# A change to a kernel

A Trainium2 kernel in raw Bass. Each change is traced through the code before it is run; then its result is given, and at the end why.

## The inputs

From the reference program:

~~~python
kernel_name = 'mk_xattn_ffn_d2_seqx_r4_2d2a1c'
~~~

The reference program's inputs, by name, type and shape:

~~~text
x: float32 [8, 256, 256]
ctx_1024: float32 [8, 256, 256]
L0_xattn_igate_w: float32 [8, 768]
L0_xattn_igate_b: float32 [8]
L0_xattn_fgate_w: float32 [8, 768]
L0_xattn_fgate_b: float32 [8]
L0_xattn_norm_w: float32 [256]
L0_ffn_Wg: float32 [256, 32]
L0_ffn_W1: float32 [32, 256, 128]
L0_ffn_W2: float32 [32, 128, 256]
L0_ffn_W3: float32 [32, 256, 128]
L0_ffn_Ws1: float32 [256, 256]
L0_ffn_Ws2: float32 [256, 256]
L0_ffn_Ws3: float32 [256, 256]
L1_xattn_pe: float32 [512, 64]
L1_xattn_W_in: float32 [256, 256]
L1_xattn_b_in: float32 [256]
L1_xattn_g_ln: float32 [256]
L1_xattn_beta_ln: float32 [256]
L1_xattn_Wp1: float32 [64, 320]
L1_xattn_bp1: float32 [320]
L1_xattn_Wp2: float32 [320, 256]
L1_xattn_bp2: float32 [256]
L1_xattn_a: float32 [1]
L1_xattn_g1: float32 [256]
L1_xattn_be1: float32 [256]
L1_xattn_W1a: float32 [256, 512]
L1_xattn_b1a: float32 [512]
L1_xattn_W1b: float32 [512, 256]
L1_xattn_b1b: float32 [256]
L1_xattn_g2: float32 [256]
L1_xattn_be2: float32 [256]
L1_xattn_W2a: float32 [256, 512]
L1_xattn_b2a: float32 [512]
L1_xattn_W2b: float32 [512, 256]
L1_xattn_b2b: float32 [256]
L1_ffn_w_router: float32 [256, 8]
L1_ffn_w_gating: float32 [256, 8]
L1_ffn_w_gate: float32 [8, 256, 1024]
L1_ffn_w_up: float32 [8, 256, 1024]
L1_ffn_w_down: float32 [8, 1024, 256]
~~~

## The kernel

This version passes the check below. Parts that the changes do not touch are left out, as marked.

~~~python
import concourse.bass as bass
from concourse import mybir
from contextlib import ExitStack
F32 = mybir.dt.float32
F32R = mybir.dt.float32r
BF16 = mybir.dt.bfloat16
U32 = mybir.dt.uint32
I32 = mybir.dt.int32
ALU = mybir.AluOpType
ACT = mybir.ActivationFunctionType
AXX = mybir.AxisListType.X
P = 128
B, SEQ, D = 8, 256, 256
NT = B * SEQ // P
NH, DH = 8, 32
E0, TOPK = 32, 4
# ... lines 17 to 27 stand in the diff
TILES = B * SEQ * TOPK // P + E0
PAIRS = TILES // 2
# ... lines 30 to 42 left out
def build(nc, dram, out_d):
    ctx = ExitStack()
    with ctx:
# ... lines 46 to 48 left out
        start, end = {}, {}
        def at(name, shape, dt=F32, off=None):
            n = 2 if dt == BF16 else 4
            for s in shape[1:]:
                n *= s
            n = (n + 63) // 64 * 64
            if off is None:
                off = top[0]
                top[0] += n
            start[name], end[name] = off, off + n
            return nc.alloc_sbuf_tensor_at(name, shape, dt, offset=off)
        x = at("x", [P, NT, D])
        dcw = at("dcw", [P, NT, D])
        ya = at("ya", [P, NT, D])
        xn = at("xn", [P, NT, D])
        xTH = at("xTH", [P, 2, NT * P], F32R)
        xTL = at("xTL", [P, 2, NT * P], F32R)
        wS = at("wS", [P, 2, UW])
# ... lines 67 to 102 left out
        etf = at("etf", [1, 2, TILES])
# ... lines 104 to 108 left out
        wg0H = at("wg0H", [P, 2, E0], F32R)
        wg0L = at("wg0L", [P, 2, E0], F32R)
# ... lines 111 to 124 stand in the diff
        alog = at("alog", [P, 1])
        ea = at("ea", [P, 1])
        nl = at("nl", [P, 4])
# ... lines 128 to 142 stand in the diff
        r3 = at("r3", [P, 256], F32, end["r2"])
        rF = at("rF", [P, 256], F32, end["r3"])
# ... lines 145 to 151 stand in the diff
        xnB = at("xnB", [P, 4, D], F32, end["xnA"])
        xnL = at("xnL", [P, 4, D], F32, end["xnB"])
        rawA = at("rawA", [P, 2, 2, BLK], F32, start["xTL"])
        fH = at("fH", [P, 2, 2, BLK], F32R, start["eS"])
# ... lines 156 to 188 left out
        FW = at("FW", [P, 4, 4, P], F32, start["wH"] + 4 * UW)
        ut = at("ut", [P, 2, 2, NH], F32, start["tF"])
# ... lines 191 to 193 left out
        FZ = at("FZ", [P, 6, P], F32, end["kc"])
        tc = at("tc", [P, 16], F32, end["FZ"])
        ended = at("ended", [P, E0], F32, end["tc"])
        sixths = at("sixths", [P, 5], F32, end["ended"])
        Win = at("Win", [P, 2, D], F32, end["FW"])
        peT = at("peT", [64, 512], F32, end["Win"])
        Wp1 = at("Wp1", [64, 320], F32, end["peT"])
# ... lines 201 to 208 stand in the diff
        PR = at("PR", [P, 512], F32, end["tv"])
        PI = at("PI", [P, 512], F32, end["PR"])
# ... lines 211 to 216 stand in the diff
            return ctx.enter_context(nc.semaphore(name))
        ident_loaded = sem("ident_loaded")
        gw_loaded = sem("gw_loaded")
        x_loaded = [sem("x0_loaded"), sem("x1_loaded")]
        ctx_loaded = sem("ctx_loaded")
        const_loaded = sem("const_loaded")
        conv_loaded = sem("conv_loaded")
# ... lines 224 to 229 left out
        dve_step = sem("dve_step")
        pool_step = sem("pool_step")
# ... lines 232 to 238 stand in the diff
        gates_done = sem("gates_done")
        gates_copied = sem("gates_copied")
        negabs_done = sem("negabs_done")
        softplus_done = sem("softplus_done")
        logf_done = sem("logf_done")
        logf_moved = sem("logf_moved")
# ... lines 245 to 263 stand in the diff
        ones_set = sem("ones_set")
        z_scaled = sem("z_scaled")
# ... lines 266 to 302 left out
        scaled = {k: sem("scaled" + k) for k in "ABL"}
# ... lines 304 to 309 stand in the diff
        slots_done = sem("slots_done")
        table_done = sem("table_done")
        zero_done = sem("zero_done")
        zeros_stored = sem("zeros_stored")
        scattered = sem("scattered")
        estage_loaded = [sem(f"estage{i}_loaded") for i in range(3)]
        ew_high = sem("ew_high")
        ew_ready = sem("ew_ready")
        tile_loaded = [sem(f"tile{i}_loaded") for i in range(4)]
        tile_stored = [sem(f"tile{i}_stored") for i in range(4)]
# ... lines 320 to 343 left out
        def wait(eng, s, value):
            if not (isinstance(value, int) and value <= 0):
                eng.wait_ge(s, value)
        def wait_low(eng, value):
            if not isinstance(value, int) or value > U8:
                eng.wait_ge(h_low, value - U8)
            elif value > 0:
# ... lines 351 to 356 stand in the diff
            i = n % YG
            return yg[:, i, :, :] if i < 4 else ya[:, 4 * i - 8:4 * i - 4, :]
# ... lines 359 to 362 left out
        def _(sp):
            xv = dram["x"].rearrange("b (h p) d -> p (b h) d", p=P)
            cv = dram["ctx"].rearrange("b (h p) d -> p (b h) d", p=P)
            sp.dma_start(ident[:, :], dram["ident"]).then_inc(ident_loaded, 16)
            sp.dma_start(cx[:, :, :], cv).then_inc(ctx_loaded, 16)
            for i in range(2):
                sp.dma_start(x[:, 8 * i:8 * i + 8, :], xv[:, 8 * i:8 * i + 8, :]).then_inc(x_loaded[i], 16)
            sp.dma_start(bcv[:, :, :], dram["bcv"]).then_inc(const_loaded, 16)
# ... lines 371 to 384 stand in the diff
            sp.wait_ge(zeros_stored, 16 * (TILES * D // UW))
            sp.wait_ge(filter_moved, 1)
            sp.wait_ge(up_done, 8)
            for i in range(2):
                sp.dma_start(rawA[:, i, :, :], dram["wab"][i].rearrange("p (a c) -> p a c", c=BLK)).then_inc(first_loaded, 16)
            for e in range(E0):
                wait(sp, ew_ready, e - 2)
                sp.dma_start(eS[:, e % 3, :], dram["wr"][e]).then_inc(estage_loaded[e % 3], 16)
            sp.wait_ge(tile_done, TILES + 1)
            for i in range(2):
                sp.dma_start(blocks(wS, 1 - i, True), dram["wab"][2 + i].rearrange("p (a c) -> p a c", c=BLK)).then_inc(stage_loaded[1 - i], 16)
            sp.wait_ge(bias_moved, 1)
# ... lines 397 to 400 left out
            for g in range(4):
                sp.wait_ge(evac_done, 4 * (M_L1 + 4 * N_L1) - 16 + 4 * (g + 1))
                sp.dma_start(ov[:, 4 * g:4 * g + 4, :], x[:, 4 * g:4 * g + 4, :]).then_inc(out_stored, 16)
            sp.wait_ge(out_stored, 64)
        @block.vector
        def _(dve):
            steps = [0]
            def link(ins):
                steps[0] += 1
                ins.then_inc(dve_step, 1)
                dve.wait_ge(dve_step, steps[0])
# ... lines 412 to 432 left out
            def row_scales(groups):
                r = slice(4 * groups[0], 4 * groups[-1] + 4)
# ... lines 435 to 437 left out
            for k, v in enumerate((-0.5, 1.0 / DH, EPS, 1e-6, -1.0)):
                dve.memset(kc[:, k:k + 1], v)
            link(dve.memset(ones[:, :], 1.0))
# ... lines 441 to 448 stand in the diff
                    statistics(x, g)
# ... lines 450 to 452 left out
            widen(range(4))
# ... lines 454 to 461 stand in the diff
            link(dve.scalar_tensor_tensor(r1[64:, :], rg[64:, :], 0.0, r3[64:, :], ALU.min, ALU.subtract))
            dve.tensor_tensor_scan(rF[64:, :], ones[64:, :], r1[64:, :], 0.0, ALU.mult, ALU.add).then_inc(logf_done, 1)
            dve.wait_ge(logf_moved, 1)
            link(dve.tensor_tensor(AE[0:64, :], rg[0:64, :], rF[0:64, :], ALU.subtract))
            link(dve.tensor_tensor_scan(rM[0:64, :], AE[0:64, :], AE[0:64, :], -3.0e38, ALU.max, ALU.max))
# ... lines 467 to 475 stand in the diff
                link(dve.tensor_tensor(wg0L[:, :, :], wg0[:, :, :], f32(wg0H[:, :, :]), ALU.subtract))
                link(dve.tensor_copy(wg1H[:, :, :], wg1[:, :, :]))
                dve.tensor_tensor(wg1L[:, :, :], wg1[:, :, :], f32(wg1H[:, :, :]), ALU.subtract).then_inc(gate_split, 1)
                low = cmp8[0:2, :, :].rearrange("p e j -> p (e j)")
                link(dve.tensor_copy(zHL[:, :], bcv[0:2, 3, :]))
                link(dve.tensor_tensor(low, bcv[0:2, 3, :], f32(zHL[:, :]), ALU.subtract))
# ... lines 482 to 487 left out
            def constant(k, shape):
                c = kc[:, k:k + 1]
# ... lines 490 to 521 stand in the diff
                p2 = ps[:, 6:8, :].rearrange("p a (c d) -> p (a c) d", d=D)
                link(dve.tensor_tensor(wf[:, :, :], p2, bcv[:, 6:7, :].to_broadcast([P, 4, D]), ALU.add))
# ... lines 524 to 526 left out
            for i in range(B * NH):
                dve.wait_ge(qk_done, i + 1)
                dve.wait_ge(decay_done, i + 1)
                wait(dve, pv_done, i - 2)
# ... lines 531 to 540 stand in the diff
                    if i % 8 < 7:
                        for n in range(first + 2 * (i % 8 - 5), first + 2 * (i % 8 - 4)):
                            last = dve.bn_stats(st[:, n, :], x[:, n, :])
                    else:
                        for n in range(first, first + 4):
                            last = dve.bn_aggr(mv[:, n, :], st[:, n, :])
                    link(last)
            def turned_high_low(g):
                for c in range(2):
                    j = 2 * g + c
                    dve.wait_ge(xT_copied, j + 1)
# ... lines 552 to 574 stand in the diff
            link(dve.tensor_tensor(x[:, 12:16, :], x[:, 12:16, :], h4, ALU.add))
# ... lines 576 to 613 left out
            dve.tensor_tensor(sc0[:, :, :], lg, bc(m1, E0), ALU.subtract).then_inc(shifted_done, 1)
# ... lines 615 to 669 left out
            def table(part):
                if part == 0:
                    dve.wait_ge(rows_turned, 1)
                    dve.tensor_copy(etf[:, :, :], ps[0:1, 7, 0:2 * P].rearrange("p (a c) -> p a c", c=P)[:, :, 0:TILES]).then_inc(rows_read, 1)
# ... lines 674 to 1019 left out
            def expert_low(it, local):
                n, b = it * 16 + (8 * U_L1 + local), local % 2
                dve.wait_ge(h_high, n + 1 - PLAIN)
                dve.tensor_tensor(hL[:, b, :], hF[:, b, :], f32(hH[:, b, :]), ALU.subtract).then_inc(h_low, 1)
# ... lines 1024 to 1050 left out
            for part in range(13, 16):
                mixed(N_L1 // 2 - 1, part // 2, part % 2)
        @block.scalar
        def _(act):
            act.dma_start(gwt[:, :, :], dram["gw"]).then_inc(gw_loaded, 16)
            for t, n in ((gbias, "gbias"), (maskT, "maskT"), (cols, "cols"), (iot, "iot"), (tilen, "tilen"), (tri, "tri"), (wg0, "wg0"),
                         (wg1, "wg1"), (alog, "alog"), (nl, "nl")):
                act.dma_start(t[tuple(slice(None) for _ in t.shape)], dram[n]).then_inc(const_loaded, 16)
            def mix_copy(j, dst):
# ... lines 1060 to 1065 stand in the diff
            act.wait_ge(const_loaded, 11 * 16)
            act.activation(ea[:, :], gbias[:, :], ACT.Exp)
            act.wait_ge(gates_done, 1)
            act.activation(rg[:, :], ps[:, 4, 0:256], ACT.Identity, bias=gbias[:, :]).then_inc(gates_copied, 1)
            act.wait_ge(negabs_done, 1)
            act.activation(r2[64:, :], r1[64:, :], ACT.Exp).then_inc(softplus_done, 1)
            act.wait_ge(softplus_done, 1)
            act.activation(r3[64:, :], r2[64:, :], ACT.Ln, bias=1.0).then_inc(softplus_done, 1)
            act.wait_ge(logf_done, 1)
            act.activation(rF[0:64, :], rF[64:, :], ACT.Copy).then_inc(logf_moved, 1)
            act.activation(ea[:, :], gbias[:, :], ACT.Exp)
            act.wait_ge(rowsT_done, 1)
            rT = ps[:, 5, 0:256].rearrange("p (h r) -> p h r", h=2)
            act.activation(aT[:, :, :], rT[:, :, 0:64], ACT.Copy)
# ... lines 1080 to 1089 stand in the diff
                act.wait_ge(rows_scaled, g // 2 + 1)
                for n in range(4 * g, 4 * g + 4):
                    act.activation(xn[:, n, :], x[:, n, :], ACT.Identity, scale=rs[:, n:n + 1], bias=sd[:, n:n + 1]).then_inc(rows_normed, 1)
            def turned_rows(g):
                for c in range(2):
                    j = 2 * g + c
                    act.wait_ge(xT_done, j + 1)
                    act.activation(xTH[:, c, g * 512:(g + 1) * 512], ps[:, TURNED[j % 4], :], ACT.Identity).then_inc(xT_copied, 1)
# ... lines 1098 to 1101 left out
                act.wait_ge(zlin_done, b + 1)
                act.activation(zn[:, b, :, :].rearrange("p r d -> p (r d)"), ps[:, (2, 5)[b % 2] if b else 4, :], ACT.Copy).then_inc(zlin_copied, 1)
# ... lines 1104 to 1115 stand in the diff
            act.wait_ge(pos1_done, 1)
            for k in range(3):
                rows = P if k < 2 else 64
                last = act.activation(h1T[0:rows, k, :], ps[0:rows, k, :], ACT.Silu, bias=cols[0:rows, 16 + k:17 + k])
            last.then_inc(pos1_silu, 1)
            turned_rows(0)
            act.activation(ea[:, :], alog[:, :], ACT.Exp).then_inc(window_done, 1)
            act.wait_ge(window_done, 1)
            act.activation(wnd[:, :], nl[:, :], ACT.Exp, scale=ea[:, :]).then_inc(window_done, 1)
# ... lines 1125 to 1135 left out
            def split_high(u, slot, loaded, plain=False):
                act.wait_ge(stage_loaded[slot], loaded)
                wait(act, down_done, (u - 1) * 8)
                act.activation(blocks(wH, slot, plain), blocks(wS, slot, plain), ACT.Copy).then_inc(w_high, 1)
# ... lines 1140 to 1144 left out
            act.activation(sc0[:, :, :], sc0[:, :, :], ACT.Exp).then_inc(exp_done, 1)
# ... lines 1146 to 1152 left out
            for i in range(8):
                silu(i, i % 2, 0)
                if 3 <= i < 7:
                    act.wait_ge(z_scaled, 1)
                    for n in range(4 * i - 12, 4 * i - 8):
                        act.activation(zt[:, n, :], zt[:, n, :], ACT.Identity, scale=rs[:, n:n + 1], bias=sd[:, n:n + 1]).then_inc(z_normed, 1)
# ... lines 1159 to 1232 left out
            def normalise(kind, g):
                src, dst = {"A": (x, xnA), "B": (ya, xnB), "L": (x, xnL)}[kind]
# ... lines 1235 to 1238 left out
                for t in range(4):
                    n = 4 * g + t
                    act.activation(dst[:, t, :], src[:, n, :], ACT.Identity, scale=scl[:, j, n:n + 1],
                                   bias=ofs[:, j, n:n + 1]).then_inc(normed[kind], 1)
# ... lines 1243 to 1247 left out
            def ffn_silu(kind, g, c):
# ... lines 1249 to 1254 left out
                act.activation(hH[:, n % 2, :], ps[:, n % 2, :], ACT.Silu, bias=cb[:, col:col + 1]).then_inc(silu_done, 1)
# ... lines 1256 to 1263 left out
            act.wait_ge(tile_done, TILES + 1)
# ... lines 1265 to 1269 left out
            def exponentials(first, count, shifts):
                s1 = sc0[:, first:first + count, 0:16]
                act.wait_ge(shifted_done, 1 + shifts)
                act.activation(s1, s1, ACT.Exp).then_inc(exp_done, 1)
# ... lines 1274 to 1351 left out
        def _(pool):
            steps = [0]
            def link(ins):
                steps[0] += 1
                ins.then_inc(pool_step, 1)
                pool.wait_ge(pool_step, steps[0])
            pool.memset(eS[:, 0:2, :], 0.0).then_inc(zero_done, 1)
            link(pool.memset(zcol[:, :], 0.0))
            pool.wait_ge(ident_loaded, 16)
            pool.tensor_copy(idb[:, :], ident[:, :])
            pool.tensor_tensor(id2[:, :], ident[:, 0:64], ident[:, 64:128], ALU.add).then_inc(id2_done, 1)
            link(pool.memset(gateW[:, :, :, :], 0.0))
            pool.wait_ge(gw_loaded, 16)
            link(pool.tensor_tensor(gwt[:, 2:4, :], gwt[:, 2:4, :], gwt[:, 4:6, :], ALU.add))
            for b in range(B):
# ... lines 1367 to 1382 stand in the diff
                hc = hC[:, b, :].rearrange("p (g d) -> p g d", d=DH)
                pool.wait_ge(head_var, b + 1)
                v = var[:, b, :, :].rearrange("p s h -> p (s h)")
                link(pool.tensor_tensor(rstd[:, b, :, :].rearrange("p s h -> p (s h)"), v, kc[:, 0:1].to_broadcast([P, 2 * NH]), ALU.pow))
                link(pool.tensor_tensor(hc, hc, rows_of(rstd[:, b, :, :]), ALU.mult))
                h2 = hC[:, b, :].rearrange("p (s d) -> p s d", s=2)
# ... lines 1389 to 1406 stand in the diff
                                   ALU.subtract).then_inc(w_low, 1)
            def low(n, b):
                pool.wait_ge(h_high, n + 1)
                pool.tensor_tensor(hL[:, b, :], hF[:, b, :], f32(hH[:, b, :]), ALU.subtract).then_inc(h_low, 1)
            def split_expert(e):
                high, low_ = eHL[:, SLOT[e % RING], 0, :], eHL[:, SLOT[e % RING], 1, :]
                if e >= RING:
                    pool.wait_ge(tile_done, pool.value_load(ptab[0:1, e - RING:e - RING + 1], min_val=1, max_val=TILES + 1))
                pool.wait_ge(estage_loaded[e % 3], e // 3 * 16 + 16)
                pool.tensor_tensor(high, eS[:, e % 3, :], zcol[:, :].to_broadcast([P, EW]), ALU.add).then_inc(ew_high, 1)
                pool.wait_ge(ew_high, e + 1)
                pool.tensor_tensor(low_, eS[:, e % 3, :], f32(high), ALU.subtract).then_inc(ew_ready, 1)
            pool.wait_ge(probs_done, 1)
            pool.wait_ge(w_high, 1)
            pool.tensor_tensor(sL[:, :], sS[:, :], f32(sH[:, :]), ALU.subtract).then_inc(w_low, 1)
            pool.wait_ge(zeros_stored, 16 * (TILES * D // UW))
            def scatter(count):
                for _ in range(count):
# ... lines 1425 to 1427 left out
                    pool.indirect_dma_start(xs_d, bass.IndirectOffsetOnAxis(ap=idS[:, n, k:k + 1], axis=0), xn[:, n, :], None,
                                            bounds_check=TILES * P - 1, oob_is_err=False).then_inc(scattered, 16)
# ... lines 1430 to 1433 left out
            def affine(g):
# ... lines 1435 to 1437 left out
                pool.tensor_tensor(t, t, bcv[:, 5:6, :].to_broadcast([P, 4, D]), ALU.add).then_inc(z_second, 1)
# ... lines 1439 to 1454 left out
            def gather(n):
# ... lines 1456 to 1458 left out
                for k in range(TOPK):
                    pool.indirect_dma_start(slot_rows(n)[:, k, :], None, ys_d, bass.IndirectOffsetOnAxis(ap=idG[:, n, k:k + 1], axis=0),
                                            bounds_check=TILES * P - 1, oob_is_err=False).then_inc(gathered[n % YG], 16)
            def add_residual(g):
                pool.wait_ge(scaled["B"], g + 1)
                t = x[:, 4 * g:4 * g + 4, :]
                pool.tensor_tensor(t, t, ya[:, 4 * g:4 * g + 4, :], ALU.add).then_inc(residual_added, 1)
# ... lines 1466 to 1479 left out
        def _(pe):
# ... lines 1481 to 1483 left out
            def mix_turned(src, j):
                g, c = j % 8 // 2, j % 2
                wait(pe, mixT_copied, j - 3)
                for t in range(4):
                    last = pe.transpose(ps[:, j % 4, t * P:(t + 1) * P], src[:, 4 * g + t, c * P:(c + 1) * P], ident[:, :])
                last.then_inc(mixT_done, 1)
# ... lines 1490 to 1495 left out
            pe.wait_ge(ctx_loaded, 16)
# ... lines 1497 to 1499 left out
            pe.wait_ge(mixT_copied, 8)
            for b in range(B):
                gates(kT, b, 2)
            for g in range(5):
# ... lines 1504 to 1507 left out
                if g > 0:
                    pe.wait_ge(mixT_copied, 8 + 2 * g)
                    gates(qT, 2 * g - 2, 0)
                    last = gates(qT, 2 * g - 1, 0)
            last.then_inc(gates_done, 1)
            pe.wait_ge(const_loaded, 11 * 16)
            pe.wait_ge(id2_done, 1)
            spare(6, 42)
            pe.wait_ge(rows_done, 1)
            for h in range(2):
# ... lines 1518 to 1549 stand in the diff
                    values(i - 2)
            values(B * NH - 2)
            values(B * NH - 1)
            def turn_rows(g):
                pe.wait_ge(rows_normed, 4 * g + 4)
                pe.wait_ge(head_read, B - 1)
# ... lines 1556 to 1576 left out
            def filter_part(lt):
                first = 256 * (lt % 2) + lt // 2
# ... lines 1579 to 1595 left out
            pe.wait_ge(mixed_done, B * NH)
            pe.wait_ge(decay_done, B * NH)
            pe.wait_ge(conv_loaded, 6 * 16)
# ... lines 1599 to 1602 left out
            pe.wait_ge(head_read, B - 1)
# ... lines 1604 to 1612 left out
            pe.wait_ge(head_read, B)
# ... lines 1614 to 1796 left out
            def turn(kind, g, idle=0, bank=2):
                i = TURNS.index((kind, g))
                src = {"A": xnA, "B": xnB, "L": xnL}[kind]
# ... lines 1800 to 1823 left out
            def ffn_down(kind, g, c):
# ... lines 1825 to 1835 left out
                for t in range(4):
# ... lines 1837 to 1839 left out
                    for q, (h, w) in enumerate(((hH, high), (hL, high), (hH, low))):
                        last = pe.matmul(o, h[:, n % 2, t * P:(t + 1) * P], w, start=False, stop=(c == 3 and q == 2),
                                         skip_group_check=True)
# ... lines 1843 to 1853 left out
            def router_logits(bank, first, count):
                pe.wait_ge(xT_low, 8 + 2 * TURNS.index(("L", (first + count) // 4 - 1)) + 2)
                for n in range(first, first + count):
                    o = ps[:, bank, (n - first) * 32:(n - first) * 32 + 32]
                    for k in range(2):
                        pe.matmul(o, xTH[:, k, n * P:(n + 1) * P], wg1HL[:, :, k, :], start=k == 0, stop=False, skip_group_check=True)
                        last = pe.matmul(o[:, 0:16], xTL[:, k, n * P:(n + 1) * P], wg1H[:, k, :], start=False, stop=k == 1,
                                         skip_group_check=True)
# ... lines 1862 to 1888 left out
            column_bias("B", [blocks(wS, 1, True), blocks(wS, 0, True)], 6).then_inc(bias_moved, 1)
# ... lines 1890 to 1938 left out
def constants(np):
# ... lines 1940 to 1948 left out
    fw = np.concatenate([doubled(forward(v)).reshape(2, P, 4, P) for v in (pos, pos + 1)]).transpose(1, 0, 2, 3)
    fz = np.zeros((P, 2, 3, P))
    both = forward(p)
    fz[:, :, 0] = both[..., :P]
    fz[:, :, 1, :FLOW] = fz[:, :, 2, FLOW:] = both[..., P:]
    fz = fz.reshape(P, 6, P)
    a = np.outer(w, np.arange(D))
    gi = np.stack([np.cos(a), -np.sin(a)]) * (2.0 / n)
# ... lines 1957 to 1963 stand in the diff
    return {"ident": np.eye(P).astype(f), "fz": fz.astype(f), "fw": fw.astype(f), "gi": gfull.astype(f),
            "maskT": mask, "tri": tri, "nl": nl.astype(f), "iot": np.tile(np.arange(E0), (P, 1)).astype(f),
            "tilen": np.tile(np.arange(TILES), (P, 1)).astype(f)}
def kernel(**inputs):
    import ml_dtypes
    import numpy as np
# ... lines 1970 to 1972 left out
    I = {k: np.asarray(v) for k, v in inputs.items()}
# ... lines 1974 to 1993 left out
    wp2 = I["L1_xattn_Wp2"]
# ... lines 1995 to 2011 left out
    dram = {k: nc.dram_tensor("in_" + k, v.shape, mybir.dt.from_np(v.dtype), kind="ExternalInput").ap() for k, v in A.items()}
# ... lines 2013 to 2016 left out
~~~

## The check

Each version is built for the chip and then run in the instruction-level simulator with its race detector on. The run must end, and the outputs must be finite and agree with the reference within bounds. A version can fail by a data race, a semaphore race, a deadlock, NaN or inf, wrong values, a read of memory that it has not written, or a refusal by the build. The simulator fills memory that was never written with NaN and refuses most reads of bytes that still belong to an earlier tile.

## Change 1, to the kernel above

~~~diff
--- before.py
+++ after.py
@@ -17,11 +17,13 @@
 CAP = 4 * (B * SEQ * TOPK) // E0
 E1 = 8
 NF = 192
+STACKS = 4
 FLOW = 64
 BLOCKS6 = ((0,), (1,), (0, 1), (2,), (3,), (2, 3))
 BLK = 512
 UW = 3 * BLK
 EPS = 1e-5
+DEN_MAX = 1e15
 ARENA = 212800 // 64 * 64
 U_FA, U_FB, U_L1 = 1, 3, 5
 N_L1 = 32
@@ -111,14 +113,13 @@
         wg1 = at("wg1", [P, 2, 16])
         wg1HL = at("wg1HL", [P, 2, 2, 16], F32R)
         wg1H, wg1L = wg1HL[:, 0, :, :], wg1HL[:, 1, :, :]
-        vext = at("vext", [P, NT, NH, DH + 1])
+        vext = at("vext", [P, NT, NH, DH + 2])
         maskT = at("maskT", [P, 384], BF16)
         idb = at("idb", [P, P], BF16)
-        gwt = at("gwt", [P, 6, 16])
         gbias = at("gbias", [P, 1])
         aT = at("aT", [P, 2, 64])
         eE = at("eE", [P, 2, 64])
-        den = at("den", [P, 2, NH])
+        den2 = at("den2", [P, 2, NH, 2])
         mean = at("mean", [P, 2, 2, NH])
         var = at("var", [P, B, 2, NH])
         rstd = at("rstd", [P, B, 2, NH])
@@ -128,15 +129,17 @@
         wnd = at("wnd", [P, 4])
         eS = at("eS", [P, 3, EW])
         assert top[0] - base <= ARENA, top[0] - base
-        sel = at("sel", [P, 64, P], F32R, start["dcw"])
+        parts = at("parts", [P, 2, 2, NT * P], F32R, start["dcw"])
+        stackA = at("stackA", [P, 2, 2, 4, SEQ], F32R, start["wS"])
+        stackB = at("stackB", [P, 2, 2, 4, SEQ], F32R, start["xTH"])
         qT = at("qT", [P, 2, NT * P], F32, start["xTH"])
         kT = at("kT", [P, 2, NT * P], F32, start["xTL"])
         xTM = at("xTM", [P, 2, NT * P], F32R, start["ya"])
-        qM = at("qM", [P, 12, SEQ], F32, start["wS"])
         gateW = at("gateW", [P, 4, B, P], F32, start["wH"])
         cx = at("cx", [P, NT, D], F32, end["gateW"])
         Dm = at("Dm", [P, 2, 384], F32, end["cx"])
         Cm = at("Cm", [P, 3, 384], F32, end["Dm"])
+        gwt = at("gwt", [P, 6, 16], F32, start["Cm"])
         rg = at("rg", [P, 256], F32, start["sc0"])
         r1 = at("r1", [P, 256], F32, end["rg"])
         r2 = at("r2", [P, 256], F32, end["r1"])
@@ -145,7 +148,7 @@
         rM = at("rM", [P, 256], F32, end["rF"])
         AE = at("AE", [P, 256], F32, end["rM"])
         ones = at("ones", [P, 256], F32, end["AE"])
-        MHL = at("MHL", [P, 256], F32R, end["ones"])
+        MHL = at("MHL", [P, 384], F32R, end["ones"])
         id2 = at("id2", [P, 64], F32R, end["MHL"])
         hC = at("hC", [P, B, 512], F32, start["xn"])
         xnA = at("xnA", [P, 4, D], F32, start["xn"])
@@ -201,8 +204,7 @@
         Wp2 = at("Wp2", [P, 3, D], F32, end["Wp1"])
         h1T = at("h1T", [P, 3, 512], F32, end["Wp2"])
         wf = at("wf", [P, 4, D], F32, start["vext"])
-        hN = at("hN", [P, 2, 512], F32, start["h1T"])
-        hQ = at("hQ", [P, 2, 512], F32, end["hN"])
+        hQ = at("hQ", [P, 2, 512], F32, start["h1T"])
         WF = at("WF", [P, 8, D], F32, start["eS"])
         WG = at("WG", [P, 8, D], F32, start["hF"])
         tv = at("tv", [P, 4, 512], F32, start["vext"])
@@ -211,6 +213,7 @@
         GI = at("GI", [P, 4, D], F32, end["PI"])
         assert end["sixths"] <= end["tF"] and end["Zs"] <= start["FW"] and end["sL"] <= start["FW"] and end["WG"] <= end["hH"] and end["sS"] <= end["hL"]
         assert end["Cm"] <= start["tF"] and end["kc"] <= end["tF"] and end["h1T"] <= start["Dm"] and end["id2"] <= end["cw2"]
+        assert end["parts"] <= end["ya"] and end["stackA"] <= start["FW"] and end["stackB"] <= end["xTH"]
         assert end["hC"] <= end["xn"] and end["hQ"] <= start["Dm"] and end["GI"] <= end["vext"] and end["WF"] <= end["eS"]
         ps = ctx.enter_context(nc.psum_tensor("ps", [P, 8, 512], F32))
         def sem(name):
@@ -232,7 +235,6 @@
         act_step = sem("act_step")
         gatew_done = sem("gatew_done")
         id2_done = sem("id2_done")
-        sel_done = sem("sel_done")
         vext_done = sem("vext_done")
         mixT_done = sem("mixT_done")
         mixT_copied = sem("mixT_copied")
@@ -245,19 +247,21 @@
         rows_done = sem("rows_done")
         rowsT_done = sem("rowsT_done")
         rowsT_copied = sem("rowsT_copied")
-        q_masked = sem("q_masked")
+        k_low = sem("k_low")
+        q_high = sem("q_high")
+        q_low = sem("q_low")
+        k_stored = sem("k_stored")
+        q_stored = sem("q_stored")
+        stack_loaded = [sem(f"stack{i}_loaded") for i in range(STACKS)]
         qk_done = sem("qk_done")
         arg_done = sem("arg_done")
         decay_done = sem("decay_done")
         mixed_done = sem("mixed_done")
         pv_done = sem("pv_done")
         head_read = sem("head_read")
-        head_scaled = sem("head_scaled")
-        head_centred = sem("head_centred")
         head_squared = sem("head_squared")
         head_var = sem("head_var")
         head_added = sem("head_added")
-        last_centred = sem("last_centred")
         probs_done = sem("probs_done")
         rows_scaled = sem("rows_scaled")
         rows_normed = sem("rows_normed")
@@ -304,6 +308,8 @@
         normed = {k: sem("normed" + k) for k in "ABL"}
         block_added = sem("block_added")
         residual_added = sem("residual_added")
+        kp_d = nc.dram_tensor("k_parts", (2, P, 2, NT * P), F32, kind="Internal").ap()
+        qp_d = nc.dram_tensor("q_parts", (2, P, 2, NT * P), F32, kind="Internal").ap()
         xs_d = nc.dram_tensor("slots_in", (TILES * P, D), F32, kind="Internal").ap()
         ys_d = nc.dram_tensor("slots_out", (TILES * P, D), F32, kind="Internal").ap()
         counts_read = sem("counts_read")
@@ -351,6 +357,8 @@
                 eng.wait_ge(shared_low, value)
         def pairs_done(k):
             return 0 if isinstance(k, int) and k <= 0 else k * 2 + 1
+        def stack(j):
+            return (stackA, stackB)[j % STACKS // 2][:, j % 2, :, :, :]
         def f32(ap):
             return ap.bitcast(F32)
         def slot_rows(n):
@@ -371,14 +379,41 @@
             def load(u, slot, src, plain=False):
                 wait(sp, w_low, u - 1)
                 sp.dma_start(blocks(wS, slot, plain), src.rearrange("p (a c) -> p a c", c=BLK)).then_inc(stage_loaded[slot], 16)
-            sp.wait_ge(zero_done, 1)
-            zv = xs_d.rearrange("(a p c) d -> a p (c d)", p=P, c=UW // D)
-            for a in range(TILES * D // UW):
-                sp.dma_start(zv[a], eS[:, 0:2, :].rearrange("p i c -> p (i c)")).then_inc(zeros_stored, 16)
+            def store_parts(to, g, signal):
+                for i in range(2):
+                    sp.dma_start(to[i, :, :, g * 512:(g + 1) * 512], f32(parts[:, i, :, g * 512:(g + 1) * 512])).then_inc(signal, 16)
+            def load_stack(j):
+                b, c = j // 2, j % 2
+                if j >= STACKS:
+                    sp.wait_ge(qk_done, 4 * (j - STACKS + 1))
+                sp.wait_ge(k_stored, 32 * (b // 2 + 1))
+                sp.wait_ge(q_stored, 32 * (b // 2 + 1))
+                for a, (of, order) in enumerate(((kp_d, (0, 1, 0)), (qp_d, (0, 0, 1)))):
+                    for r, i in enumerate(order):
+                        src = of[i, :, c, b * SEQ:(b + 1) * SEQ].rearrange("(h d) t -> d h t", d=DH)
+                        sp.dma_start(f32(stack(j)[r * DH:(r + 1) * DH, a, :, :]), src).then_inc(stack_loaded[j % STACKS], 16)
+            for g in range(4):
+                sp.wait_ge(k_low, 2 * g + 2)
+                store_parts(kp_d, g, k_stored)
+            for g in range(4):
+                sp.wait_ge(q_low, 2 * g + 2)
+                store_parts(qp_d, g, q_stored)
+                if g == 0:
+                    load_stack(0)
+                if g == 2:
+                    sp.wait_ge(gates_done, 1)
+                    for j in range(1, STACKS):
+                        load_stack(j)
             sp.wait_ge(gates_done, 1)
             sp.wait_ge(vext_done, 1)
             for t, n in ((FZ, "fz"), (FW, "fw"), (Win, "win"), (peT, "pet"), (Wp1, "wp1"), (Wp2, "wp2")):
                 sp.dma_start(t[tuple(slice(None) for _ in t.shape)], dram[n]).then_inc(conv_loaded, 16)
+            sp.wait_ge(zero_done, 1)
+            zv = xs_d.rearrange("(a p c) d -> a p (c d)", p=P, c=UW // D)
+            for a in range(TILES * D // UW):
+                if STACKS + a < 2 * B:
+                    load_stack(STACKS + a)
+                sp.dma_start(zv[a], eS[:, 0:2, :].rearrange("p i c -> p (i c)")).then_inc(zeros_stored, 16)
             sp.wait_ge(pv_done, B * NH)
             sp.dma_start(GI[:, :, :], dram["gi"]).then_inc(inverse_loaded, 16)
             sp.dma_start(sS[:, :], dram["w0"][0]).then_inc(stage_loaded[0], 16)
@@ -441,8 +476,8 @@
             dve.tensor_copy(one[:, :], ones[0:2, 0:P]).then_inc(ones_set, 1)
             dve.wait_ge(ones_set, 1)
             dve.memset(vext[:, :, :, DH:DH + 1], 1.0)
-            dve.wait_ge(id2_done, 1)
-            dve.nop().then_inc(sel_done,1)
+            dve.wait_ge(ctx_loaded, 16)
+            link(dve.tensor_copy(vext[:, :, :, 0:DH], cx[:, :, :].rearrange("p n (h d) -> p n h d", h=NH)))
             for i in range(2):
                 dve.wait_ge(x_loaded[i], 16)
                 for g in (2 * i, 2 * i + 1):
@@ -454,8 +489,16 @@
             link(row_scales(range(4)))
             for n in range(NT):
                 dve.tensor_scalar(xn[:, n, :], x[:, n, :], mv[:, n, 0:1], rs[:, n:n + 1], ALU.subtract, ALU.mult).then_inc(norm_done, 1)
-            dve.wait_ge(ctx_loaded, 16)
-            dve.tensor_copy(vext[:, :, :, 0:DH], cx[:, :, :].rearrange("p n (h d) -> p n h d", h=NH)).then_inc(vext_done, 1)
+            for g in range(4):
+                last = dve.tensor_reduce(vext[:, 4 * g:4 * g + 4, :, DH + 1], vext[:, 4 * g:4 * g + 4, :, 0:DH], AXX, ALU.add)
+                if g == 3:
+                    link(last)
+                    dve.tensor_scalar(vext[:, :, :, DH + 1], vext[:, :, :, DH + 1], 1.0 / DH, None, ALU.mult).then_inc(vext_done, 1)
+                dve.wait_ge(k_stored, 32 * (g + 1))
+                for c in range(2):
+                    cols_ = slice(g * 512, (g + 1) * 512)
+                    dve.wait_ge(mixT_copied, 8 + 2 * g + c + 1)
+                    dve.tensor_copy(parts[:, 0, c, cols_], qT[:, c, cols_]).then_inc(q_high, 1)
             dve.wait_ge(gates_copied, 1)
             dve.scalar_tensor_tensor(r1[64:, :], rg[64:, :], -1.0, rg[64:, :], ALU.mult, ALU.min).then_inc(negabs_done, 1)
             dve.wait_ge(softplus_done, 2)
@@ -467,9 +510,11 @@
             link(dve.tensor_tensor(r3[0:64, :], rF[0:64, :], rM[0:64, :], ALU.add))
             dve.tensor_scalar(AE[64:, :], r3[0:64, :], -1.0, None, ALU.mult)
             link(dve.tensor_scalar(r1[0:64, :], rM[0:64, :], -1.0, None, ALU.mult))
-            link(dve.tensor_copy(MHL[0:64, :], r1[0:64, :]))
-            link(dve.tensor_tensor(r2[0:64, :], r1[0:64, :], f32(MHL[0:64, :]), ALU.subtract))
-            dve.tensor_copy(MHL[64:, :], r2[0:64, :]).then_inc(rows_done, 1)
+            link(dve.tensor_copy(MHL[0:64, P:], r1[0:64, :]))
+            link(dve.tensor_tensor(r2[0:64, :], r1[0:64, :], f32(MHL[0:64, P:]), ALU.subtract))
+            dve.tensor_copy(MHL[0:64, 0:P], r1[0:64, P:])
+            dve.tensor_copy(MHL[64:, 0:P], r2[0:64, P:])
+            dve.tensor_copy(MHL[64:, P:], r2[0:64, :]).then_inc(rows_done, 1)
             def split_gates():
                 dve.wait_ge(const_loaded, 11 * 16)
                 link(dve.tensor_copy(wg0H[:, :, :], wg0[:, :, :]))
@@ -490,32 +535,24 @@
                 while len(c.shape) < len(shape):
                     c = c.unsqueeze(len(c.shape))
                 return c.to_broadcast(shape)
-            def head_normaliser(b, o):
-                dve.wait_ge(pv_done, 8 * (b + 1))
-                dve.tensor_copy(den[:, :, :], o[:, :, :, DH])
-                link(dve.tensor_tensor(ut[:, 0, :, :], o[:, :, :, DH], constant(4, [P, 2, NH]), ALU.mult))
-                link(dve.tensor_tensor(den[:, :, :], den[:, :, :], ut[:, 0, :, :], ALU.max))
-                link(dve.tensor_tensor(den[:, :, :], den[:, :, :], eE[:, :, 8 * b:8 * b + 8], ALU.max))
-                link(dve.tensor_tensor(den[:, :, :], den[:, :, :], constant(3, [P, 2, NH]), ALU.add))
-                link(dve.reciprocal(den[:, :, :], den[:, :, :]))
+            den = den2[:, :, :, 0]
             def head_work(b, part):
-                o = ps[:, 4 + 2 * (b % 2):6 + 2 * (b % 2), 0:NH * (DH + 1)].rearrange("p s (h d) -> p s h d", h=NH)
-                v = hN[:, b % 2, :].rearrange("p (s h d) -> p s h d", s=2, h=NH)
+                o = ps[:, 4 + 2 * (b % 2):6 + 2 * (b % 2), 0:NH * (DH + 2)].rearrange("p s (h d) -> p s h d", h=NH)
                 if part == 0:
-                    head_normaliser(b, o)
+                    dve.wait_ge(pv_done, 8 * (b + 1))
+                    link(dve.tensor_copy(den2[:, :, :, :], o[:, :, :, DH:DH + 2]))
+                    dve.tensor_tensor(hC[:, b, :].rearrange("p (s h d) -> p s h d", s=2, h=NH), o[:, :, :, 0:DH],
+                                      den2[:, :, :, 1].unsqueeze(3).to_broadcast([P, 2, NH, DH]), ALU.subtract).then_inc(head_read, 1)
                 if part == 1:
-                    wait(dve, head_centred, b - 1)
-                    dve.tensor_tensor(v, o[:, :, :, 0:DH], den[:, :, :].unsqueeze(3).to_broadcast([P, 2, NH, DH]),
-                                      ALU.mult).then_inc(head_read, 1)
+                    link(dve.scalar_tensor_tensor(den, den, -1.0, den, ALU.mult, ALU.max))
+                    link(dve.tensor_tensor(den, den, eE[:, :, 8 * b:8 * b + 8], ALU.max))
+                    link(dve.tensor_scalar(den, den, 1e-6, DEN_MAX, ALU.add, ALU.min))
+                    link(dve.scalar_tensor_tensor(mean[:, b % 2, :, :], den, EPS, den, ALU.mult, ALU.mult))
                 if part == 2:
-                    dve.wait_ge(head_read, b + 1)
-                    link(dve.tensor_reduce(mean[:, b % 2, :, :], v, AXX, ALU.add))
-                    dve.tensor_tensor(mean[:, b % 2, :, :], mean[:, b % 2, :, :], constant(1, [P, 2, NH]), ALU.mult).then_inc(head_scaled, 1)
-                if part == 3:
                     dve.wait_ge(head_squared, b + 1)
                     q = hQ[:, b % 2, :].rearrange("p (s h d) -> p s h d", s=2, h=NH)
                     link(dve.tensor_reduce(var[:, b, :, :], q, AXX, ALU.add))
-                    dve.tensor_tensor(var[:, b, :, :], var[:, b, :, :], constant(2, [P, 2, NH]), ALU.add).then_inc(head_var, 1)
+                    dve.tensor_tensor(var[:, b, :, :], var[:, b, :, :], mean[:, b % 2, :, :], ALU.add).then_inc(head_var, 1)
             def filter_rows():
                 dve.wait_ge(window_done, 2)
                 dve.wait_ge(pos2_done, 1)
@@ -531,10 +568,10 @@
                 dve.scalar_tensor_tensor(Cm[:, i % 3, :], ps[:, i % 2, 0:384], float(DH) ** -0.5, Dm[:, i % 2, :],
                                          ALU.mult, ALU.mult).then_inc(mixed_done, 1)
                 b = i // NH
-                if i >= 8 and i % 8 in (2, 3, 4):
+                if i >= 8 and i % 8 in (2, 3):
                     head_work(b - 1, i % 8 - 2)
                 if i >= 16 and i % 8 == 1:
-                    head_work(b - 2, 3)
+                    head_work(b - 2, 2)
                 if b in (4, 6) and i % 8 in (5, 6, 7):
                     first = 2 * (b - 4)
                     dve.wait_ge(head_added, b - 2)
@@ -552,23 +589,17 @@
                     dve.tensor_tensor(xTM[:, c, g * 512:(g + 1) * 512], ps[:, TURNED[j % 4], :], f32(xTH[:, c, g * 512:(g + 1) * 512]),
                                       ALU.subtract).then_inc(xT_low, 1)
             dve.wait_ge(zeros_stored, 16 * (TILES * D // UW))
-            head_work(B - 2, 3)
-            for part in range(3):
+            head_work(B - 2, 2)
+            for part in range(2):
                 head_work(B - 1, part)
-            dve.wait_ge(head_scaled, B)
             pair = hC[:, B - 2:B, :].rearrange("p b (g d) -> p (b g) d", d=DH)
-            dve.tensor_tensor(hC[:, B - 1, :].rearrange("p (g d) -> p g d", d=DH), hN[:, (B - 1) % 2, :].rearrange("p (g d) -> p g d", d=DH),
-                              mean[:, (B - 1) % 2, :, :].rearrange("p s h -> p (s h)").unsqueeze(2).to_broadcast([P, 2 * NH, DH]),
-                              ALU.subtract).then_inc(last_centred, 1)
             widen(range(2))
             row_scales(range(2)).then_inc(rows_scaled, 1)
-            head_work(B - 1, 3)
+            head_work(B - 1, 2)
             v, y = (t[:, B - 2:B, :, :] for t in (var, rstd))
             dve.wait_ge(head_var, B)
             first_root(v, y)
             newton(v, y, ut[:, :, :, :], 3)
-            dve.wait_ge(last_centred, 1)
-            dve.wait_ge(head_centred, B - 1)
             link(dve.tensor_tensor(pair, pair, y.rearrange("p b s h -> p (b s h)").unsqueeze(2).to_broadcast([P, 4 * NH, DH]), ALU.mult))
             h4 = hC[:, B - 2:B, :].rearrange("p b (s d) -> p (b s) d", s=2)
             link(dve.tensor_tensor(h4, h4, bcv[:, 2:3, :].to_broadcast([P, 4, D]), ALU.mult))
@@ -1060,6 +1091,8 @@
                 act.wait_ge(mixT_done, j + 1)
                 act.activation(dst, ps[:, j % 4, :], ACT.Identity).then_inc(mixT_copied, 1)
             for j in range(8):
+                act.wait_ge(mixT_done, j + 1)
+                act.activation(parts[:, 0, j % 2, (j // 2) * 512:(j // 2 + 1) * 512], ps[:, j % 4, :], ACT.Identity)
                 mix_copy(j, kT[:, j % 2, (j // 2) * 512:(j // 2 + 1) * 512])
             for j in range(8):
                 mix_copy(8 + j, qT[:, j % 2, (j // 2) * 512:(j // 2 + 1) * 512])
@@ -1080,10 +1113,7 @@
             act.activation(eE[:, :, :], rT[:, :, 64:128], ACT.Exp).then_inc(rowsT_copied, 1)
             act.wait_ge(rowsT_copied, 1)
             def square(b):
-                if b < B - 1:
-                    act.wait_ge(head_centred, b + 1)
-                else:
-                    act.wait_ge(last_centred, 1)
+                act.wait_ge(head_read, b + 1)
                 wait(act, head_var, b - 1)
                 act.activation(hQ[:, b % 2, :], hC[:, b, :], ACT.Square, scale=float(DH) ** -0.5).then_inc(head_squared, 1)
             def normalise_rows(g):
@@ -1104,12 +1134,11 @@
             for i in range(B * NH):
                 act.wait_ge(arg_done, i + 1)
                 wait(act, mixed_done, i - 1)
-                act.activation(Dm[:, i % 2, 0:256], ps[:, 2 + i % 2, 0:256], ACT.Exp, bias=aT[:, 0, i:i + 1])
-                act.activation(Dm[:, i % 2, 256:384], ps[:, 2 + i % 2, 256:384], ACT.Exp, bias=aT[:, 1, i:i + 1]).then_inc(decay_done, 1)
+                act.activation(Dm[:, i % 2, P:], ps[:, 2 + i % 2, P:384], ACT.Exp, bias=aT[:, 0, i:i + 1])
+                act.activation(Dm[:, i % 2, 0:P], ps[:, 2 + i % 2, 0:P], ACT.Exp, bias=aT[:, 1, i:i + 1]).then_inc(decay_done, 1)
                 if i >= 8 and i % 8 == 6:
                     square(i // 8 - 1)
             copy_context(0)
-            act.wait_ge(q_masked, B * NH)
             square(B - 1)
             normalise_rows(0)
             normalise_rows(1)
@@ -1367,16 +1396,17 @@
                 for a in range(2):
                     last = pool.tensor_copy(gateW[:, :, b, 64 * a + 8 * b:64 * a + 8 * b + 8], gwt[:, 0:4, 8 * a:8 * a + 8])
             last.then_inc(gatew_done, 1)
-            link(pool.memset(qM[:, :, :], 0.0))
+            def low_parts(src, first, signal):
+                for j in range(8):
+                    g, c = j // 2, j % 2
+                    cols_ = slice(g * 512, (g + 1) * 512)
+                    pool.wait_ge(mixT_copied, first + j + 1)
+                    if first:
+                        pool.wait_ge(q_high, j + 1)
+                    pool.tensor_tensor(parts[:, 1, c, cols_], src[:, c, cols_], f32(parts[:, 0, c, cols_]), ALU.subtract).then_inc(signal, 1)
+            low_parts(kT, 0, k_low)
+            low_parts(qT, 8, q_low)
             pool.wait_ge(const_loaded, 11 * 16)
-            def mask_queries(heads):
-                for i in heads:
-                    if i < B * NH:
-                        r, c, t0 = DH * (i % 4), i % NH // 4, i // NH * SEQ
-                        wait(pool, qk_done, i - 11)
-                        pool.tensor_copy(qM[r:r + DH, i % 12, :], qT[r:r + DH, c, t0:t0 + SEQ]).then_inc(q_masked, 1)
-                        pool.wait_ge(q_masked, i + 1)
-            pool.wait_ge(mixT_copied, 16)
             def rows_of(ap):
                 return ap.rearrange("p s h -> p (s h)").unsqueeze(2).to_broadcast([P, 2 * NH, DH])
             def finish(b):
@@ -1389,18 +1419,8 @@
                 link(pool.tensor_tensor(h2, h2, bcv[:, 2:3, :].to_broadcast([P, 2, D]), ALU.mult))
                 pool.tensor_tensor(x[:, 2 * b:2 * b + 2, :], x[:, 2 * b:2 * b + 2, :], h2, ALU.add).then_inc(head_added, 1)
                 pool.wait_ge(head_added, b + 1)
-            def centre(b):
-                hc = hC[:, b, :].rearrange("p (g d) -> p g d", d=DH)
-                pool.wait_ge(head_scaled, b + 1)
-                pool.tensor_tensor(hc, hN[:, b % 2, :].rearrange("p (g d) -> p g d", d=DH), rows_of(mean[:, b % 2, :, :]),
-                                   ALU.subtract).then_inc(head_centred, 1)
-                pool.wait_ge(head_centred, b + 1)
-            mask_queries(range(12))
-            for b in range(B - 1):
-                mask_queries(range(8 * b + 12, 8 * b + 20))
-                centre(b)
-                if b:
-                    finish(b - 1)
+            for b in range(B - 2):
+                finish(b)
             def split_low(u, slot, plain=False):
                 pool.wait_ge(w_high, u + 1)
                 pool.tensor_tensor(blocks(wL, slot, plain), blocks(wS, slot, plain), f32(blocks(wH, slot, plain)),
@@ -1518,32 +1538,29 @@
                 last = pe.transpose(ps[:, 5, h * P:(h + 1) * P], AE[:, h * P:(h + 1) * P], ident[:, :])
             last.then_inc(rowsT_done, 1)
             spare(6, 4)
-            pe.wait_ge(sel_done, 1)
             pe.wait_ge(vext_done, 1)
             pe.wait_ge(rowsT_copied, 1)
             def scores(i):
-                b, h = i // NH, i % NH
-                c = h // 4
-                t0 = b * SEQ
+                j = i // 4
+                k, q = (stack(j)[0:3 * DH, a, i % 4, :] for a in range(2))
                 wait(pe, mixed_done, i - 1)
-                pe.wait_ge(q_masked, i + 1)
-                pe.matmul(ps[:, i % 2, 0:256], kT[:, c, t0:t0 + P], qM[:, i % 12, :], start=True, stop=True)
-                pe.matmul(ps[:, i % 2, 256:384], kT[:, c, t0 + P:t0 + SEQ], qM[:, i % 12, P:],
-                          start=True, stop=True).then_inc(qk_done, 1)
+                if i % 4 == 0:
+                    pe.wait_ge(stack_loaded[j % STACKS], 96 * (j // STACKS + 1))
+                pe.matmul(ps[:, i % 2, P:384], k[:, 0:P], q, start=True, stop=True)
+                pe.matmul(ps[:, i % 2, 0:P], k[:, P:], q[:, P:], start=True, stop=True).then_inc(qk_done, 1)
                 wait(pe, decay_done, i - 1)
-                pe.matmul(ps[:, 2 + i % 2, 0:384], idb[:, :], maskT[:, :], start=True, stop=False, skip_group_check=True)
-                pe.matmul(ps[:, 2 + i % 2, 0:256], id2[:, i:i+1].to_broadcast([P, P]), MHL[:, :], start=False, stop=False, skip_group_check=True)
-                pe.matmul(ps[:, 2 + i % 2, 256:384], id2[:, i:i+1].to_broadcast([P, P]), MHL[:, P:SEQ], start=False, stop=True,
+                pe.matmul(ps[:, 2 + i % 2, 0:256], idb[:, :], maskT[:, 0:256], start=True, stop=False, skip_group_check=True)
+                pe.matmul(ps[:, 2 + i % 2, 0:384], id2[:, i:i + 1].to_broadcast([P, P]), MHL[:, :], start=False, stop=True,
                           skip_group_check=True).then_inc(arg_done, 1)
             def values(i):
                 b, h = i // NH, i % NH
-                o0, o1 = (ps[:, 4 + 2 * (b % 2) + s, h * (DH + 1):(h + 1) * (DH + 1)] for s in range(2))
+                o0, o1 = (ps[:, 4 + 2 * (b % 2) + s, h * (DH + 2):(h + 1) * (DH + 2)] for s in range(2))
                 pe.wait_ge(mixed_done, i + 1)
                 if h == 0:
                     wait(pe, head_read, b - 1)
-                pe.matmul(o0, Cm[:, i % 3, 0:P], vext[:, 2 * b, h, :], start=True, stop=True)
-                pe.matmul(o1, Cm[:, i % 3, P:2 * P], vext[:, 2 * b, h, :], start=True, stop=False)
-                pe.matmul(o1, Cm[:, i % 3, 2 * P:3 * P], vext[:, 2 * b + 1, h, :], start=False, stop=True).then_inc(pv_done, 1)
+                pe.matmul(o0, Cm[:, i % 3, P:2 * P], vext[:, 2 * b, h, :], start=True, stop=True)
+                pe.matmul(o1, Cm[:, i % 3, 2 * P:3 * P], vext[:, 2 * b, h, :], start=True, stop=False)
+                pe.matmul(o1, Cm[:, i % 3, 0:P], vext[:, 2 * b + 1, h, :], start=False, stop=True).then_inc(pv_done, 1)
             for i in range(B * NH):
                 scores(i)
                 if i >= 2:
@@ -1957,7 +1974,7 @@
     gfull = np.stack([gi[:, :P], np.concatenate([gi[:, P:], gi[:, P:]], 1)], 1).reshape(4, P, D).transpose(1, 0, 2)
     t, s = np.arange(P)[:, None], np.arange(P)[None, :]
     mask = np.zeros((P, 3 * P))
-    mask[:, 0:P] = mask[:, 2 * P:] = np.where(t <= s, 0.0, -1e30)
+    mask[:, 0:P] = mask[:, P:2 * P] = np.where(t <= s, 0.0, -1e30)
     tri = np.stack([(t < s) * 1.0, np.ones((P, P))], 1)
     nl = -np.stack([2 * p, 2 * (p + P), 2 * p + 1, 2 * (p + P) + 1], 1)
     f = np.float32
~~~

### Trace

1. The hunks in order.
- Constants `STACKS` and `DEN_MAX` are added.
- `vext` widens from 33 to 34 per head, `den` becomes `den2`, and `gwt` moves onto `Cm`.
- `parts` lies on dcw/ya, `stackA` on wS and the start of wH, `stackB` on xTH. `sel` and `qM` go.
- `MHL` grows to 384 columns, `hN` goes, and an assert is added.
- Semaphores `k_low`, `q_high`, `q_low`, `k_stored`, `q_stored` and `stack_loaded[4]` come in. The masking and centring semaphores go.
- DRAM scratch `kp_d` and `qp_d` is added, with the helper `stack(j)`.
- SP stores parts, loads stacks, and does the zero stores later.
- DVE copies vext early, reduces the mean column, copies q high parts, lays out MHL anew and does the head work unnormalised.
- ACT writes the k high parts, squares hC, and swaps the Exp column ranges.
- Pool makes the low parts; masking and centring go.
- PE scores use K=96 stacks, and arg and value columns are permuted. The host mask changes.

2. Space. `vext` grows 16·8·4 = 512 bytes, `den2` grows 64, and `gwt` frees 384, so the net is about 192 bytes. The full arena sum has omitted lines and cannot be formed. `parts` is 2·2·2048·4 = 32768 bytes, exactly dcw plus ya. `stackA` is 16384 bytes, 4096 past the 12288 of wS, and stays below FW at 18432 if wH follows wS. That adjacency is left to the assert.

3. Do the permuted columns agree? Columns 0:128 hold keys 128..255 by queries 128..255 (`k[:, P:], q[:, P:]`), and P:384 hold keys 0..127 by all queries. The mask is triangular in 0:P and P:2P, and 256:384 takes no mask matmul. Its first write is the second matmul, `start=False`. The first matmul's start clears the written bits of the whole bank, so by the Trainium skill's PSUM page those columns are overwritten. MHL 0:P takes `r1[0:64, P:]`, and P: takes all columns; both match. ACT uses `aT[:, 1]` for 0:P, and `values` takes P:2P, 2P:3P, then 0:P with vext row 2b+1. All agree.

4. Does the stacked product hold? k rows are (high, low, high) and q rows (high, high, low), so 96 rows give hh + lh + hl. Pool's low part is src minus high. Correct.

5. Does the head normalisation hold? vext column 33 is the sum times 1/32, so column 33 of the output is the head mean of the unnormalised output. hC is o minus that mean. Square with scale 32^-0.5, summed, gives its variance, and `mean` holds EPS·den². Multiplying by rstd then equals normalising o/den with EPS. den is clamped at 1e15, so EPS·den² stays near 1e25, finite. `mean[:, b % 2]` is written at i = 8b+11 and read at 8b+17; slot reuse comes two batches later. hQ reuse is held by `wait(act, head_var, b - 1)`. Clean.

6. New names. The k high part is written by an ACT activation without an increment, followed in the same FIFO by `mix_copy`, whose increment Pool waits on. q high overwrites k high after `k_stored`, and q low follows `q_high`. `gwt` on Cm is last read before `gatew_done`, long before the first Cm write. vext columns 0..33 are all written before `vext_done`.

7. Deadlock? SP runs the k stores, the q stores, and `load_stack(0)` after q group 0. It then waits gates_done, which needs mixT_copied 16 from ACT and PE, neither of which awaits SP's stacks. `load_stack(4+a)` waits qk_done 4·(a+1), for example 4 for j=4 and 48 for j=15, and PE reaches these with the earlier four stacks. DVE waits k_stored up to 128, all issued before the q stores. There are 96·256/1536 = 16 zero stores, and a = 0..11 carry loads. No cycle appears in the printed lines.

8. `stack_loaded`. Each stack issues 6 DMAs of 16 = 96. The next load on the same semaphore waits on qk_done of that stack, which follows PE's own wait at 96. Each semaphore therefore has one stack in flight, and the wait is exact.

9. `k_stored`. The writer is `store_parts(kp_d, g, k_stored)`: two DMAs, 32 per group, and between groups SP waits only `sp.wait_ge(k_low, 2 * g + 2)`. The waiters are DVE, `dve.wait_ge(k_stored, 32 * (g + 1))`, and load_stack. Can another group's increments meet a wait? First trip: group 0 is issued at k_low 2. Group 1 is issued at k_low 4, with no wait on group 0's completion and none on DVE's wait for 32. With four DMAs in flight, 20 from group 0 plus 12 from group 1 also make 32. The DMA page of the Trainium skill states that each of up to 16 engines posts its own +1, that completion is not FIFO per issuing engine, and that two DMAs in flight on one semaphore can let such a wait pass early. Middle trip: a wait at 64 can likewise be met with group 2's increments. Only 128 is exact.

10. What follows? DVE may then overwrite `parts[:, 0, c, 0:512]` while group 0's store still reads it. `load_stack(0)` waits k_stored 32 with all four groups issued, so it may read kp_d before group 0 has landed. The printed baseline splits such cases: `x_loaded` is a list of two, and `estage_loaded` is a ring. No later line closes this.

11. `q_stored`. `load_stack(0)` waits 32 right after group 0 alone is issued, so that wait is exact. Stacks 1 to 3 wait 32 after groups 0 to 2 are issued, but SP has already passed 32 in order. Stack 4 (b=2) waits 64 with all groups in flight, the same ambiguity.

12. stackB over qT. Element (j%2)·2048 + a·1024 + h·256 + t falls on qT index c·2048 + col, so stack 2 covers all of qT c=0 on partitions 0..95, and stack 3 covers c=1. They are issued at `if g == 2`, after q_low ≥ 6 and gates_done. DVE's group 3 copy and Pool's j=6 and 7 read qT columns 1536..2047. Does gates_done cover them? It orders only PE's reads and ACT's copies; q_high 7, 8 and q_low 7, 8 are awaited only later, at g == 3. This is a second fault: an unordered write over qT.

13. Weighing. The riskiest parts are the cumulative `k_stored` waits and the stackB load over qT. Both lack an ordering line. The k_stored wait comes first in execution, at DVE's g = 0 trip, before any stackB load. The forecast is a semaphore race on `k_stored`, with the qT data race the alternative if same-queue stores are treated as ordered.

Verdict before the run: it fails with a semaphore race (chance of passing: 13 in 100).

### Result

The version failed with a semaphore race.

~~~text
SemaphoreRace: DVE (I-598) waits for semaphore $134 k_stored >= 32, which can be met by SP (I-204) (incremented it to 16), SP (I-205) (incremented it to 32) and also by SP (I-213) (incremented it to 112), SP (I-214) (incremented it to 128): on hardware the wait may pass after either.
~~~

## Trying a fix

Step 9 found it: I-204 and I-205 are group 0's stores (16, 32), I-213 and I-214 group 3's (112, 128), all on `k_stored`. `q_stored` has step 11's same slip. One semaphore per group cures both; step 12's stack loads must also follow `q_low` 8.

~~~diff
--- before.py
+++ after.py
@@ -205,5 +205,5 @@
         h1T = at("h1T", [P, 3, 512], F32, end["Wp2"])
         wf = at("wf", [P, 4, D], F32, start["vext"])
-        hQ = at("hQ", [P, 2, 512], F32, start["h1T"])
+        hQ = at("hQ", [P, 2, 512], F32, start["h1T"] + 4096)
         WF = at("WF", [P, 8, D], F32, start["eS"])
         WG = at("WG", [P, 8, D], F32, start["hF"])
@@ -251,6 +251,6 @@
         q_high = sem("q_high")
         q_low = sem("q_low")
-        k_stored = sem("k_stored")
-        q_stored = sem("q_stored")
+        k_stored = [sem(f"k{i}_stored") for i in range(4)]
+        q_stored = [sem(f"q{i}_stored") for i in range(4)]
         stack_loaded = [sem(f"stack{i}_loaded") for i in range(STACKS)]
         qk_done = sem("qk_done")
@@ -387,6 +387,6 @@
                 if j >= STACKS:
                     sp.wait_ge(qk_done, 4 * (j - STACKS + 1))
-                sp.wait_ge(k_stored, 32 * (b // 2 + 1))
-                sp.wait_ge(q_stored, 32 * (b // 2 + 1))
+                sp.wait_ge(k_stored[b // 2], 32)
+                sp.wait_ge(q_stored[b // 2], 32)
                 for a, (of, order) in enumerate(((kp_d, (0, 1, 0)), (qp_d, (0, 0, 1)))):
                     for r, i in enumerate(order):
@@ -395,11 +395,11 @@
             for g in range(4):
                 sp.wait_ge(k_low, 2 * g + 2)
-                store_parts(kp_d, g, k_stored)
+                store_parts(kp_d, g, k_stored[g])
             for g in range(4):
                 sp.wait_ge(q_low, 2 * g + 2)
-                store_parts(qp_d, g, q_stored)
+                store_parts(qp_d, g, q_stored[g])
                 if g == 0:
                     load_stack(0)
-                if g == 2:
+                if g == 3:
                     sp.wait_ge(gates_done, 1)
                     for j in range(1, STACKS):
@@ -495,5 +495,5 @@
                     link(last)
                     dve.tensor_scalar(vext[:, :, :, DH + 1], vext[:, :, :, DH + 1], 1.0 / DH, None, ALU.mult).then_inc(vext_done, 1)
-                dve.wait_ge(k_stored, 32 * (g + 1))
+                dve.wait_ge(k_stored[g], 32)
                 for c in range(2):
                     cols_ = slice(g * 512, (g + 1) * 512)
~~~

Each store semaphore now gets exactly two increments of 16, so 32 is exact. At `g == 3`, `q_low` 8 covers the last `qT` reads. Moving `hQ` back 4096 bytes, its old place, keeps batch 7's squares clear of ACT's `h1T[:, 1]` write, which no printed wait orders after DVE's reduce; the `Dm` assert held there before. Six more semaphores should fit. Left-out lines remain the main risk. Chance of passing: 76 in 100.

The patched version passed the check.

The pass confirms the cure: each `k_stored[g]` and `q_stored[g]` counts one group, so 32 is exact; it was not run on a chip. Stack 1 lies in `stackA`, off `qT`, so loading it at `g == 3` adds order that only stacks 2 and 3 need and gives up an overlap. The `g == 3` and `hQ` edits were not tested alone; the `hQ` edit also guesses at the left-out lines behind `pos1_done`.

## Why change 1 failed

The rule is the one step 9 used: when DMAs in flight share a semaphore, a count below their total does not show which have landed. Before the change these lines had no DRAM round trip to order: Pool copied queries within SBUF, under `q_masked`. For `qT`, the rule is that a load over a buffer is ordered after the last compute reads of it.

Results on a chip could be wrong: the DMA page records stale data measured on trn2 from this sharing.

The trace in hindsight. The forecast of the trace was right. Step 9 decided it, with the 20 plus 12 counter-example; the message instead names the last group's stores.

Step 5 ends "Clean." too broadly. `start["h1T"]` puts `hQ[:, 1]` at bytes 2048 to 4095, exactly `h1T` index 1. `rows_scaled` precedes `head_work(B - 1, 2)`, so the printed waits do not order DVE's last `hQ` read before ACT's Silu write; what `pos1_done` depends on is left out. The step checked only reuse within `hQ`. The patched version moves `hQ` off that index, but no run reported a race there.

Step 10's second case is too strong. `load_stack(0)` also waits for `q_stored` 32, exact by step 11. Those stores have the shape and the queue of the k stores issued before them, and an engine's increment lands only after its earlier writes, so group 0 of `kp_d` has landed by then. DVE's overwrite of `parts` stands.

Step 12's second fault stands in the code, not run to a report. The patched version lacks it: stacks 1 to 3 load at `g == 3`, after the wait for `q_low` 8.

Step 2's adjacency rested on left-out lines, but its asserts run before any instruction is emitted, so the report shows that its bounds held. Of the doubts in step 13, the first result settles the semaphore one only.

To carry over. When several groups of DMAs share one cumulative semaphore, check at each partial wait whether a later group may already be in flight, ordered neither after the wait nor after the increments that it counts. If so, give each group its own semaphore, hold the later group back, or wait for the total.
